# A change to a kernel

A Trainium2 kernel in Tile for eight cores. Each change is traced through the code before it is run; then its result is given, and at the end why.

## The inputs

From the reference program:

~~~python
kernel_name = 'mk_adaln_d1_jaxref_r4_eddf33'
~~~

The reference program's inputs, by name, type and shape, before any split over the cores:

~~~text
L0_attn_x: bfloat16 [16, 1024, 256]
L0_attn_q_w: bfloat16 [256, 256]
L0_attn_q_b: bfloat16 [256]
L0_attn_k_w: bfloat16 [256, 256]
L0_attn_k_b: bfloat16 [256]
L0_attn_v_w: bfloat16 [256, 256]
L0_attn_v_b: bfloat16 [256]
L0_attn_o_w: bfloat16 [256, 256]
L0_attn_o_b: bfloat16 [256]
L0_ffn_w_gate: bfloat16 [704, 256]
L0_ffn_w_up: bfloat16 [704, 256]
L0_ffn_w_down: bfloat16 [256, 704]
L0_c: bfloat16 [16, 256]
L0_wmod: bfloat16 [256, 1536]
~~~

## The kernel

This version passes the check below. Lines that stand in the diff are not repeated here, as marked.

~~~python
import numpy as np
import concourse.bass as bass
import concourse.tile as tile
from concourse import mybir
from contextlib import ExitStack
F32 = mybir.dt.float32
BF = mybir.dt.bfloat16
F16 = mybir.dt.float16
I32 = mybir.dt.int32
I16 = mybir.dt.int16
ACT = mybir.ActivationFunctionType
OP = mybir.AluOpType
X = mybir.AxisListType.X
D, H, HD, S, I = 256, 16, 16, 1024, 704
CR = 63
def input_shard_spec():
    ax = ("core_a", "core_b", "hbm")
    return {
        "L0_attn_x": (ax, None, None),
        "L0_c": (ax, None),
        "L0_ffn_w_gate": (ax, None),
        "L0_ffn_w_up": (ax, None),
        "L0_ffn_w_down": (ax, None),
    }
def _consts(nc):
    slopes = np.array([(2.0 ** -0.5) * (2.0 ** -0.5) ** i for i in range(H)], np.float32)
    pos = np.arange(S, dtype=np.float32)
    ali = slopes[:, None] * pos[None, :]
    hi = ali.astype(np.float16)
    lo = (ali - hi.astype(np.float32)).astype(np.float16)
    kaug = np.zeros((2, 2, 16, 8, 512), np.float16)
    qaug = np.zeros((2, 16, 8, 512), np.float16)
    for h in range(H):
        for c in range(2):
            kaug[c, h % 2, 0, h // 2] = hi[h, 512 * c:512 * c + 512]
            kaug[c, h % 2, 1, h // 2] = lo[h, 512 * c:512 * c + 512]
            kaug[c, h % 2, 15, h // 2] = 1.0
        qaug[h % 2, 0, h // 2] = 1.0
        qaug[h % 2, 1, h // 2] = 1.0
    p = np.arange(64)[:, None]
    f = np.arange(128)[None, :]
    B = -60000.0
    msk = np.stack([np.where(f > p, B, 0.0), np.where(f > p + 64, B, 0.0),
                    np.where(p > f, B, 0.0), np.where(p + 64 > f, B, 0.0)], 1)
    msk = np.concatenate([msk, msk], 0).astype(np.float16)
    i64 = np.concatenate([np.eye(64), np.eye(64)], 0).astype(np.float16)
    c = {}
    c["kaug"] = nc.inline_tensor(kaug, name="c_kaug")
    c["qaug"] = nc.inline_tensor(qaug, name="c_qaug")
    c["msk"] = nc.inline_tensor(msk, name="c_msk")
    c["i64"] = nc.inline_tensor(i64, name="c_i64")
    c["id32"] = nc.inline_tensor(np.eye(128, dtype=np.float32), name="c_id32")
    c["id16"] = nc.inline_tensor(np.eye(128, dtype=np.float16), name="c_id16")
    c["nid16"] = nc.inline_tensor((-np.eye(128)).astype(np.float16), name="c_nid16")
    return c
def kernel(tc, ins, outs):
    nc = tc.nc
    V, G, A, PE, SP = nc.vector, nc.gpsimd, nc.scalar, nc.tensor, nc.sync
    consts = _consts(nc)
    x_in, c_in = ins["L0_attn_x"], ins["L0_c"]
    out = outs[0]
    with ExitStack() as es:
# ... lines 63 to 72 stand in the diff
        SP.dma_start(cs[:], c_in[:, :])
        xs = []
        for b in range(2):
            xt = cp.tile([128, 8, D], BF, name=f"xt{b}")
            xs.append(xt)
        def load_x(b, q):
            SP.dma_start(xs[b][:, 4 * q:4 * q + 4, :], x_in[b, 512 * q:512 * q + 512, :].rearrange("(t p) f -> p t f", p=128))
        load_x(0, 0)
        wm = cp.tile([128, 2, 6 * D], BF, name="wm")
        A.dma_start(wm[:], ins["L0_wmod"].rearrange("(k p) f -> p k f", p=128))
        id32 = cp.tile([128, 128], F32, name="id32")
        id16 = cp.tile([128, 128], F16, name="id16")
        nid16 = cp.tile([128, 128], F16, name="nid16")
        msk = cp.tile([128, 4, 128], F16, name="msk")
        i64 = cp.tile([128, 64], F16, name="i64")
        A.dma_start(id32[:], consts["id32"][:, :])
        SP.dma_start(id16[:], consts["id16"][:, :])
        wns = {}
        for nm in ("k", "q", "v", "o"):
            wn = wp.tile([128, 2, D], BF, name="wn", bufs=3)
            (A if nm in "qk" else SP).dma_start(wn[:], ins[f"L0_attn_{nm}_w"].rearrange("(k p) f -> p k f", p=128))
            wns[nm] = wn
        bcol = cp.tile([128, 3, 2], BF, name="bcol")
        for i, nm in enumerate(("q", "k", "v")):
            SP.dma_start(bcol[:, i, :], ins[f"L0_attn_{nm}_b"].rearrange("(k p) -> p k", p=128))
        SP.dma_start(nid16[:], consts["nid16"][:, :])
        SP.dma_start(msk[:], consts["msk"][:, :, :])
        SP.dma_start(i64[:], consts["i64"][:, :])
        idb = cp.tile([128, 128], BF, name="idb")
        V.tensor_copy(idb[:], id16[:])
        zero = cp.tile([128, 136], F16, name="zero")
        V.memset(zero[:], 0.0)
        QA, KA, VA = {}, {}, {}
        def alloc_attn(b, c):
            qa = bp.tile([128, 8, 512], F16, name="QA", bufs=2)
            ka = bp.tile([128, 8, 512], F16, name="KA", bufs=3)
            va = bp.tile([128, 4, H, HD + 1], F16, name="VA", bufs=4)
            for j in range(2):
                SP.dma_start(qa[64 * j + 48:64 * j + 64, :, :], consts["qaug"][j, :, :, :])
                SP.dma_start(ka[64 * j + 48:64 * j + 64, :, :], consts["kaug"][c, j, :, :, :])
            G.memset(va[:, :, :, HD:HD + 1], 1.0)
            QA[b, c], KA[b, c], VA[b, c] = qa, ka, va
        ct = cp.tile([2, D], F32, name="ct")
        A.activation(ct[:], cs[:], ACT.Tanh, scale=0.5)
        V.scalar_tensor_tensor(ct[:], ct[:], 1.0, cs[:], op0=OP.add, op1=OP.mult)
        c2 = ct
        V.tensor_scalar(c2[:], ct[:], 128.0, None, op0=OP.mult)
        sT = cp.tile([128, 2, 2], F32, name="sT")
        p0 = ps([128, 2, 2])
        for k in range(2):
            PE.transpose(p0[:, k, :], c2[:, 128 * k:128 * k + 128], id32[0:2, 0:2])
        V.tensor_copy(sT[:], p0[:])
        sH = cp.tile([128, 2, 2], F16, name="sH")
        sL = cp.tile([128, 2, 2], F16, name="sL")
        V.tensor_copy(sH[:], sT[:])
        V.tensor_sub(sL[:], sT[:], sH[:])
        modT = cp.tile([128, 4, 2], F32, name="modT")
        for m in range(4):
            p0 = ps([128, 2])
            n = 0
            for k in range(2):
                for s_ in (sH, sL):
                    PE.matmul(p0[:], lhsT=wm[:, k, 128 * m:128 * m + 128], rhs=s_[:, k, :], start=n == 0, stop=n == 3)
                    n += 1
            V.tensor_scalar(modT[:, m, :], p0[:], 1.0 / 256, 1.0 if m >= 2 else 0.0, op0=OP.mult, op1=OP.add)
        ones = cp.tile([128, 128], F16, name="ones")
        V.memset(ones[:], 1.0)
        wT = {}
        def load_wT(nm):
            t = cp.tile([128, 2, D], BF, name=f"w{nm}T")
            p0 = ps([128, 2, D], BF)
            for k in range(2):
                for m in range(2):
                    PE.transpose(p0[:, k, 128 * m:128 * m + 128], wns[nm][:, m, 128 * k:128 * k + 128], idb[:])
            if nm == "q":
                A.activation(t[:], p0[:], ACT.Copy, scale=0.25)
            else:
                A.activation(t[:], p0[:], ACT.Copy)
            wT[nm] = t
        for nm in ("k", "q", "v"):
            load_wT(nm)
# ... lines 154 to 166 stand in the diff
            nb = wp.tile([128, 4], F32, name="lnb")
            V.tensor_scalar(v[:, :nt], mv[:, :nt, 1], 1e-5, None, op0=OP.add)
            V.tensor_scalar(y[:, :nt].bitcast(I32), v[:, :nt].bitcast(I32), 1, None, op0=OP.logical_shift_right)
            V.tensor_scalar(y[:, :nt].bitcast(I32), y[:, :nt].bitcast(I32), -1.0, float(0x5F3759DF), op0=OP.mult, op1=OP.add)
            for _ in range(3):
                V.tensor_tensor(a[:, :nt], y[:, :nt], y[:, :nt], op=OP.mult)
                V.scalar_tensor_tensor(a[:, :nt], a[:, :nt], -0.5, v[:, :nt], op0=OP.mult, op1=OP.mult)
# ... lines 174 to 222 stand in the diff
            mx = wp.tile([128, 2, 2, 4, W], F32, name=f"mx{c}")
            for g2 in range(2):
                g = 2 * gg + g2
                for t in range(4):
                    for cc in range(W):
# ... lines 228 to 234 stand in the diff
                            if last:
                                for u in range(2):
                                    PE.matmul(p0[:, nk - 128 + 64 * u:nk - 64 + 64 * u], lhsT=msk[o:o + 64, 2 + u, :], rhs=i64[o:o + 64, :],
                                              start=False, stop=u == 1, tile_position=(o, 0), skip_group_check=True)
                            V.tensor_reduce(mx[:, j, g2, t, cc:cc + 1], p0[:, :nk], axis=X, op=OP.max)
            m16 = wp.tile([128, 16], F16, name="m16")
            if c == 0:
                V.tensor_copy(m16[:], mx[:].rearrange("p j g t w -> p (j g t w)"))
            else:
                V.tensor_tensor(m16[:].rearrange("p (j g t) -> p j g t", j=2, g=2), mx[:, :, :, :, 0], mx[:, :, :, :, 1], op=OP.max)
            pT = ps([16, 128])
            PE.matmul(pT[:], lhsT=m16[:], rhs=nid16[:], start=True, stop=True)
            mT = wp.tile([16, 128], F16, name="mT")
# ... lines 248 to 326 stand in the diff
            wmine = cp.tile([128, NW], F16, name="wmine")
            G.memset(wmine[:], 0.0)
            for i, nm in enumerate(("gate", "up")):
# ... lines 330 to 356 stand in the diff
            sLB = cp.tile([128, 2, 2, 128], F16, name="sLB")
            sH32 = cp.tile([128, 2, 2], F32, name="sH32")
            sL32 = cp.tile([128, 2, 2], F32, name="sL32")
            G.tensor_copy(sH32[:], sH[:])
            G.tensor_copy(sL32[:], sL[:])
            for k in range(2):
                for b in range(2):
                    G.tensor_scalar(sHB[:, k, b, :], ones[:], sH32[:, k, b:b + 1], None, op0=OP.mult)
# ... lines 365 to 376 stand in the diff
                    elif nm == "cb":
                        A.activation(t[:], p0[:], ACT.Copy, scale=1.0 / 256, bias=1.0)
                    else:
                        sg = wp.tile([128, D], F32, name="sg", bufs=1)
                        mg = wp.tile([128, D], F32, name="mg", bufs=1)
                        A.activation(t[:], p0[:], ACT.Copy, scale=1.0 / 256)
                        V.tensor_scalar(sg[:], t[:], 0.0, 2.0, op0=OP.is_ge, op1=OP.mult)
                        V.scalar_tensor_tensor(mg[:], t[:], -1.0, t[:], op0=OP.mult, op1=OP.max)
# ... lines 385 to 391 stand in the diff
            V.memset(one1[:], 1.0)
# ... lines 393 to 398 stand in the diff
                PE.matmul(pbo[:], lhsT=bvB[:, k, :], rhs=wT["o"][:, k, :], start=False, stop=k == 1)
            for b in range(2):
# ... lines 401 to 406 stand in the diff
                for k in range(2):
                    w32 = wp.tile([128, D], F32, name="w32", bufs=1)
                    G.tensor_tensor(w32[:], wT["o"][:, k, :], rowmod["ga", b][:], op=OP.mult)
# ... lines 410 to 505 stand in the diff
~~~

## The check

Each version is built for the chip and then run in the instruction-level simulator with its race detector on. The run must end, and the outputs must be finite and agree with the reference within bounds. A version can fail by a data race, a semaphore race, a deadlock, NaN or inf, wrong values, a read of memory that it has not written, or a refusal by the build. The simulator fills memory that was never written with NaN and refuses most reads of bytes that still belong to an earlier tile. Tile gives a tile its slot at its first write; tiles of one tag take their slots in the order in which the code first writes them, while other ready work may be reordered; a deadlock over slots is found when the kernel is built.

## Change 1, to the kernel above

~~~diff
--- before.py
+++ after.py
@@ -63,10 +63,11 @@
         cp = es.enter_context(tc.sbuf_pool(name="const", bufs=1))
         bp = es.enter_context(tc.sbuf_pool(name="batch", bufs=2))
         wp = es.enter_context(tc.sbuf_pool(name="work", bufs=2))
-        pp = es.enter_context(tc.sbuf_pool(name="pexp", bufs=5))
-        stp = es.enter_context(tc.psum_pool(name="st", bufs=2))
+        pp = es.enter_context(tc.sbuf_pool(name="pexp", bufs=10))
+        stp = es.enter_context(tc.psum_pool(name="st", bufs=3))
         op = es.enter_context(tc.psum_pool(name="acc", bufs=1))
-        mp = es.enter_context(tc.psum_pool(name="misc", bufs=3))
+        xp = es.enter_context(tc.psum_pool(name="mxp", bufs=2))
+        mp = es.enter_context(tc.psum_pool(name="misc", bufs=2))
         def ps(shape, dt=F32):
             return mp.tile(shape, dt, name="mps", tag="mps")
         cs = cp.tile([2, D], BF, name="cs")
@@ -154,13 +155,12 @@
         bc32 = cp.tile([128, 3, 2], F32, name="bc32")
         V.tensor_copy(bc32[:], bcol[:])
         V.tensor_scalar(bc32[:, 0, :], bcol[:, 0, :], 0.25, None, op0=OP.mult)
-        def ln_stats(tiles):
-            nt = len(tiles)
-            mv = wp.tile([128, 4, 2], F32, name="mv")
-            for i, t in enumerate(tiles):
+        def ln_acc(mv, tiles, a, e):
+            for i in range(a, e):
                 st6 = wp.tile([128, 6], F32, name="st6", bufs=4)
-                V.bn_stats(st6[:], t)
+                V.bn_stats(st6[:], tiles[i])
                 V.bn_aggr(mv[:, i, :], st6[:])
+        def ln_fin(mv, nt):
             v = wp.tile([128, 4], F32, name="lnv")
             y = wp.tile([128, 4], F32, name="lny")
             a = wp.tile([128, 4], F32, name="lna")
@@ -174,49 +174,114 @@
                 V.scalar_tensor_tensor(y[:, :nt], a[:, :nt], 1.5, y[:, :nt], op0=OP.add, op1=OP.mult)
             V.scalar_tensor_tensor(nb[:, :nt], mv[:, :nt, 0], -1.0, y[:, :nt], op0=OP.mult, op1=OP.mult)
             return y, nb
-        def stage_qkv(b, hf):
-            alloc_attn(b, hf)
+        qk_ready = set()
+        used = [0, 0]
+        def acq(k=0):
+            while used[k] >= 2:
+                yield
+            used[k] += 1
+        def rel(k=0):
+            used[k] -= 1
+        def qkv(b, hf):
             sc = nc.dram_tensor(f"sc{b}{hf}", [2, 2, 256, 512], F16)
-            r, nb = ln_stats([xs[b][:, 4 * hf + t, :] for t in range(4)])
+            tl = [xs[b][:, 4 * hf + t, :] for t in range(4)]
+            mv = wp.tile([128, 4, 2], F32, name="mv")
+            ln_acc(mv, tl, 0, 2)
+            yield
+            ln_acc(mv, tl, 2, 4)
+            yield
+            r, nb = ln_fin(mv, 4)
             hH = bp.tile([128, 2, 512], F16, name="hH")
             hL = bp.tile([128, 2, 512], F16, name="hL")
-            n = wp.tile([128, 4, D], F32, name="h2")
+            n = wp.tile([128, 4, D], F32, name="h2", bufs=1)
             for t in range(4):
-                G.tensor_scalar(n[:, t, :], xs[b][:, 4 * hf + t, :], r[:, t:t + 1], nb[:, t:t + 1], op0=OP.mult, op1=OP.add)
+                G.tensor_scalar(n[:, t, :], tl[t], r[:, t:t + 1], nb[:, t:t + 1], op0=OP.mult, op1=OP.add)
+            yield
+            yield
             for k in range(2):
+                yield from acq()
                 p0 = ps([128, 512])
                 for t in range(4):
                     PE.transpose(p0[:, 128 * t:128 * t + 128], n[:, t, 128 * k:128 * k + 128], id32[:])
+                yield
                 h32 = wp.tile([128, 512], F32, name="h32")
                 A.activation(h32[:], p0[:], ACT.Identity, bias=modT[:, k, b:b + 1], scale=modT[:, 2 + k, b:b + 1])
+                rel()
                 V.tensor_copy(hH[:, k, :], h32[:])
                 G.tensor_sub(hL[:, k, :], h32[:], hH[:, k, :])
+                yield
+            alloc_attn(b, hf)
             for nm, dst, i in (("k", KA[b, hf], 1), ("q", QA[b, hf], 0)):
                 for m in range(2):
                     hi = wp.tile([128, 512], F16, name="hi", bufs=3)
                     lo = wp.tile([128, 512], F16, name="lo", bufs=3)
+                    yield from acq()
                     p0 = ps([128, 512])
                     nn = 0
-                    for k in range(2):
-                        for s_ in (hH, hL):
+                    for s_ in (hH, hL):
+                        for k in range(2):
                             PE.matmul(p0[:], lhsT=wT[nm][:, k, 128 * m:128 * m + 128], rhs=s_[:, k, :], start=nn == 0, stop=nn == 3)
                             nn += 1
+                    yield
                     bias = bc32[:, i, m:m + 1]
                     A.activation(hi[:], p0[:], ACT.Identity, bias=bias)
                     V.scalar_tensor_tensor(lo[:], p0[:], bias, hi[:], op0=OP.add, op1=OP.subtract)
+                    rel()
                     SP.dma_start(sc[i, 0, 128 * m:128 * m + 128, :], hi[:])
                     SP.dma_start(sc[i, 1, 128 * m:128 * m + 128, :], lo[:])
+                    yield
                 for s_, w in enumerate((0, 1, 0) if nm == "k" else (0, 0, 1)):
                     for j in range(2):
                         SP.dma_start(dst[64 * j + 16 * s_:64 * j + 16 * s_ + 16, :, :],
                                      sc[i, w, :, :].rearrange("(g j d) c -> j d g c", j=2, d=16)[j])
             for t2 in range(2):
+                yield from acq()
                 p0 = ps([128, 2, D])
                 for t in range(2):
                     for k in range(2):
                         o = 128 * (2 * t2 + t)
                         PE.matmul(p0[:, t, :], lhsT=hH[:, k, o:o + 128], rhs=wT["v"][:, k, :], start=k == 0, stop=k == 1)
+                yield
                 A.activation(VA[b, hf][:, 2 * t2:2 * t2 + 2, :, 0:HD], p0[:].rearrange("p t (h d) -> p t h d", d=HD), ACT.Copy)
+                rel()
+                yield
+            qk_ready.add((b, hf))
+        def max_ops(b, c, g):
+            qa = QA[b, c]
+            W = c + 1
+            mx = wp.tile([128, 2, 4, W], F32, name=f"mx{c}", bufs=4)
+            out_ = []
+            def op(t, cc):
+                nk = 512 if cc < c else 128 * (t + 1)
+                last = cc == c
+                pj = [xp.tile([128, 512], F32, name="xps") for j in range(2)]
+                for j in range(2):
+                    o = 64 * j
+                    PE.matmul(pj[j][:, :nk], lhsT=qa[o:o + CR, g, 128 * t:128 * t + 128], rhs=KA[b, cc][o:o + CR, g, 0:nk],
+                              start=True, stop=not last, tile_position=(o, 0), skip_group_check=True)
+                if last:
+                    for u in range(2):
+                        for j in range(2):
+                            o = 64 * j
+                            PE.matmul(pj[j][:, nk - 128 + 64 * u:nk - 64 + 64 * u], lhsT=msk[o:o + 64, 2 + u, :], rhs=i64[o:o + 64, :],
+                                      start=False, stop=u == 1, tile_position=(o, 0), skip_group_check=True)
+                for j in range(2):
+                    V.tensor_reduce(mx[:, j, t, cc:cc + 1], pj[j][:, :nk], axis=X, op=OP.max)
+            def fin0():
+                m16 = wp.tile([128, 8], F16, name="m16")
+                if W == 1:
+                    V.tensor_copy(m16[:], mx[:].rearrange("p j t w -> p (j t w)"))
+                else:
+                    V.tensor_tensor(m16[:].rearrange("p (j t) -> p j t", j=2), mx[:, :, :, 0], mx[:, :, :, 1], op=OP.max)
+                return m16
+            def fin1(m16):
+                pT = xp.tile([8, 128], F32, name="xps")
+                PE.matmul(pT[:], lhsT=m16[:], rhs=nid16[:], start=True, stop=True)
+                mT = wp.tile([8, 128], F16, name="mT")
+                V.tensor_copy(mT[:], pT[:])
+                for j in range(2):
+                    SP.dma_start(qa[64 * j + CR:64 * j + CR + 1, g, :], mT[4 * j:4 * j + 4, :])
+            return [(op, t, cc) for t in range(4) for cc in range(W)], fin0, fin1
         def stage_max(b, c, gg):
             qa = QA[b, c]
             W = c + 1
@@ -228,7 +293,7 @@
                         nk = 512 if cc < c else 128 * (t + 1)
                         for j in range(2):
                             o = 64 * j
-                            p0 = ps([128, 512])
+                            p0 = xp.tile([128, 512], F32, name="xps")
                             last = cc == c
                             PE.matmul(p0[:, :nk], lhsT=qa[o:o + CR, g, 128 * t:128 * t + 128], rhs=KA[b, cc][o:o + CR, g, 0:nk],
                                       start=True, stop=not last, tile_position=(o, 0), skip_group_check=True)
@@ -248,79 +313,88 @@
             V.tensor_copy(mT[:], pT[:])
             for j in range(2):
                 SP.dma_start(qa[64 * j + CR:64 * j + CR + 1, 2 * gg:2 * gg + 2, :], mT[8 * j:8 * j + 8, :])
-        def stage_attn(b, c, g, Ab):
+        Os, Ps, Abs = {}, {}, {}
+        def qk_exp(b, c, g, kt):
             qa = QA[b, c]
-            O = op.tile([128, 4, 2, HD + 1], F32, name="O")
-            PE.matmul(O[:].rearrange("p a b c -> p (a b c)"), lhsT=zero[:, 0:128], rhs=zero[:, 0:136], start=True, stop=False, skip_group_check=True)
-            for kt in range(4 * c + 4):
-                q0 = max(0, 128 * kt - 512 * c)
-                n = 512 - q0
-                ka = KA[b, kt // 4]
-                kc = 128 * (kt % 4)
-                st = stp.tile([128, 2, 512], F32, name="sps")
-                for j in range(2):
-                    o = 64 * j
-                    PE.matmul(st[:, j, :n], lhsT=ka[o:o + 64, g, kc:kc + 128], rhs=qa[o:o + 64, g, q0:512],
-                              start=True, stop=kt < 4 * c, tile_position=(o, 0), skip_group_check=True)
-                if kt >= 4 * c:
-                    for u in range(2):
-                        for j in range(2):
-                            o = 64 * j
-                            PE.matmul(st[:, j, 64 * u:64 * u + 64], lhsT=msk[o:o + 64, u, :], rhs=i64[o:o + 64, :], start=False,
-                                      stop=u == 1, tile_position=(o, 0), skip_group_check=True)
-                P = pp.tile([128, 2, 512], BF, name="P")
-                A.activation(P[:, :, :n], st[:, :, :n], ACT.Exp)
-                for j in range(2):
-                    for qt in range(q0 // 128, 4):
-                        off = 128 * qt - q0
-                        PE.matmul(O[:, qt, j, :], lhsT=P[:, j, off:off + 128], rhs=VA[b, kt // 4][:, kt % 4, 2 * g + j, :],
-                                  start=False, stop=kt == 4 * c + qt, skip_group_check=True)
-            R = wp.tile([128, 4, 2], F32, name="R")
-            V.reciprocal(R[:], O[:, :, :, HD])
-            V.tensor_tensor(Ab[:, :, 32 * g:32 * g + 32].rearrange("p t (j d) -> p t j d", j=2), O[:, :, :, 0:HD],
-                            R[:].unsqueeze(3).broadcast_to([128, 4, 2, HD]), op=OP.mult)
-        Abs = {}
-        def attention(b, c):
-            Ab = bp.tile([128, 4, D], F16, name="Ab")
-            Abs[b, c] = Ab
-            stage_max(b, c, 0)
-            for gg in range(4):
-                if gg < 3:
-                    stage_max(b, c, gg + 1)
-                for g2 in range(2):
-                    stage_attn(b, c, 2 * gg + g2, Ab)
+            q0 = max(0, 128 * kt - 512 * c)
+            n = 512 - q0
+            ka = KA[b, kt // 4]
+            kc = 128 * (kt % 4)
+            sts = [stp.tile([128, 512], F32, name="sps") for j in range(2)]
+            for j in range(2):
+                o = 64 * j
+                PE.matmul(sts[j][:, :n], lhsT=ka[o:o + 64, g, kc:kc + 128], rhs=qa[o:o + 64, g, q0:512],
+                          start=True, stop=kt < 4 * c, tile_position=(o, 0), skip_group_check=True)
+            if kt >= 4 * c:
+                for u in range(2):
+                    for j in range(2):
+                        o = 64 * j
+                        PE.matmul(sts[j][:, 64 * u:64 * u + 64], lhsT=msk[o:o + 64, u, :], rhs=i64[o:o + 64, :], start=False,
+                                  stop=u == 1, tile_position=(o, 0), skip_group_check=True)
+            pj = []
+            for j in range(2):
+                P = pp.tile([128, 512], BF, name="P")
+                A.activation(P[:, :n], sts[j][:, :n], ACT.Exp)
+                pj.append(P)
+            Ps[b, c, g, kt] = pj
+        def pv(b, c, g, kt):
+            q0 = max(0, 128 * kt - 512 * c)
+            if kt == 0:
+                O = op.tile([128, 4, 2, HD + 1], F32, name="O")
+                Os[b, c, g] = O
+                PE.matmul(O[:].rearrange("p a b c -> p (a b c)"), lhsT=zero[:, 0:128], rhs=zero[:, 0:136], start=True, stop=False, skip_group_check=True)
+            O = Os[b, c, g]
+            pj = Ps.pop((b, c, g, kt))
+            for j in range(2):
+                for qt in range(q0 // 128, 4):
+                    off = 128 * qt - q0
+                    PE.matmul(O[:, qt, j, :], lhsT=pj[j][:, off:off + 128], rhs=VA[b, kt // 4][:, kt % 4, 2 * g + j, :],
+                              start=False, stop=kt == 4 * c + qt, skip_group_check=True)
+            if kt == 4 * c + 3:
+                Ab = Abs[b, c]
+                R = wp.tile([128, 4, 2], F32, name="R")
+                V.reciprocal(R[:], O[:, :, :, HD])
+                V.tensor_tensor(Ab[:, :, 32 * g:32 * g + 32].rearrange("p t (j d) -> p t j d", j=2), O[:, :, :, 0:HD],
+                                R[:].unsqueeze(3).broadcast_to([128, 4, 2, HD]), op=OP.mult)
         C22 = float(2 ** 22)
         def quant32(src, dst, P, nb):
-            mx = wp.tile([128, 64], F32, name="qmx")
-            rs = wp.tile([128, 64], F32, name="qrs")
+            mx = wp.tile([128, 44], F32, name="qmx", bufs=3)
+            rs = wp.tile([128, 44], F32, name="qrs", bufs=3)
             V.tensor_reduce(mx[:P, :nb], src, axis=X, op=OP.max, apply_absolute_value=True)
             V.tensor_scalar(mx[:P, :nb], mx[:P, :nb], 1.0 / 6.0, 1e-12, op0=OP.mult, op1=OP.max)
             V.reciprocal(rs[:P, :nb], mx[:P, :nb])
             V.tensor_scalar(rs[:P, :nb], rs[:P, :nb], 1.0 - 2.0 ** -22, None, op0=OP.mult)
-            y = wp.tile([128, 64, 16], F32, name="qy", bufs=1)
-            m = wp.tile([128, 64, 16], F32, name="qm", bufs=1)
-            q = wp.tile([128, 64, 16], F16, name="qq", bufs=1)
+            y = wp.tile([128, 44, 16], F32, name="qy")
+            m = wp.tile([128, 44, 16], F32, name="qm")
+            q = wp.tile([128, 44, 16], F16, name="qq")
             G.tensor_tensor(y[:P, :nb], src, rs[:P, :nb].unsqueeze(2).broadcast_to([P, nb, 16]), op=OP.mult)
+            yield
+            yield
             V.tensor_scalar(m[:P, :nb].bitcast(I32), y[:P, :nb].bitcast(I32), 0x7F800000, None, op0=OP.bitwise_and)
             V.tensor_scalar(m[:P, :nb], m[:P, :nb], 1.0, 1.5 * C22, op0=OP.max, op1=OP.mult)
             V.tensor_tensor(y[:P, :nb], y[:P, :nb], m[:P, :nb], op=OP.add)
             V.tensor_tensor(q[:P, :nb], y[:P, :nb], m[:P, :nb], op=OP.subtract)
             G.tensor_tensor(dst, q[:P, :nb], mx[:P, :nb].unsqueeze(2).broadcast_to([P, nb, 16]), op=OP.mult)
+            yield
+            yield
         def quant16(src, dst, nb):
-            mx = wp.tile([128, 48], F32, name="hmx")
-            rs = wp.tile([128, 48], F32, name="hrs")
-            ms = wp.tile([128, 48], F32, name="hms")
+            mx = wp.tile([128, 44], F32, name="hmx", bufs=3)
+            rs = wp.tile([128, 44], F32, name="hrs", bufs=3)
             V.tensor_reduce(mx[:, :nb], src, axis=X, op=OP.max, apply_absolute_value=True)
             V.tensor_scalar(mx[:, :nb], mx[:, :nb], 1.0 / 6.0, 1e-12, op0=OP.mult, op1=OP.max)
             V.reciprocal(rs[:, :nb], mx[:, :nb])
-            y = wp.tile([128, 44, 16], F16, name="hy")
+            y = wp.tile([128, 44, 16], F16, name="hy", bufs=3)
             m = wp.tile([128, 44, 16], F16, name="hm")
             G.tensor_tensor(y[:, :nb], src, rs[:, :nb].unsqueeze(2).broadcast_to([128, nb, 16]), op=OP.mult)
+            yield
+            yield
             V.tensor_scalar(m[:, :nb].bitcast(I16), y[:, :nb].bitcast(I16), 0x7C00, None, op0=OP.bitwise_and)
             V.tensor_scalar(m[:, :nb], m[:, :nb], 1.0, 768.0, op0=OP.max, op1=OP.mult)
             V.tensor_tensor(y[:, :nb], y[:, :nb], m[:, :nb], op=OP.add)
             V.tensor_tensor(y[:, :nb], y[:, :nb], m[:, :nb], op=OP.subtract)
             G.tensor_tensor(dst, y[:, :nb], mx[:, :nb].unsqueeze(2).broadcast_to([128, nb, 16]), op=OP.mult)
+            yield
+            yield
         NW = 2 * 88 * 2 + 6 * 32
         wall = cp.tile([128, 8, NW], F16, name="wall")
         def ffn_weights():
@@ -330,27 +404,43 @@
                 wn = wp.tile([88, D], BF, name="fwn")
                 SP.dma_start(wn[:], ins[f"L0_ffn_w_{nm}"][:, :])
                 wq = wp.tile([88, D], F16, name="fwq")
-                quant32(wn[:].rearrange("p (a e) -> p a e", e=16), wq[:].rearrange("p (a e) -> p a e", e=16), 88, 16)
+                yield from quant32(wn[:].rearrange("p (a e) -> p a e", e=16), wq[:].rearrange("p (a e) -> p a e", e=16), 88, 16)
+                yield from acq()
                 p0 = ps([128, 2, 88], F16)
                 for k in range(2):
                     PE.transpose(p0[:, k, :], wq[:, 128 * k:128 * k + 128], id16[:88, :88])
+                yield
                 V.tensor_copy(wmine[:, 176 * i:176 * i + 176], p0[:].rearrange("p k n -> p (k n)"))
+                rel()
+                yield
             wn = wp.tile([32, I], BF, name="fwn2", bufs=1)
             SP.dma_start(wn[:], ins["L0_ffn_w_down"][:, :])
             wq = wp.tile([32, I], F16, name="fwq2", bufs=1)
-            quant32(wn[:].rearrange("p (a e) -> p a e", e=16), wq[:].rearrange("p (a e) -> p a e", e=16), 32, 44)
+            yield from quant32(wn[:].rearrange("p (a e) -> p a e", e=16), wq[:].rearrange("p (a e) -> p a e", e=16), 32, 44)
+            yield from acq()
             p0 = ps([128, 6, 32], F16)
             for k in range(6):
                 P = 128 if k < 5 else 64
                 PE.transpose(p0[:P, k, :], wq[:, 128 * k:128 * k + P], id16[:32, :32])
+            yield
             V.tensor_copy(wmine[:, 352:352 + 160], p0[:, 0:5, :].rearrange("p k n -> p (k n)"))
             V.tensor_copy(wmine[:64, 512:544], p0[:64, 5, :])
-            with tc.collective(replica_groups=[list(range(8))], shared_outs=[wall[:]], sems=1) as cc:
-                (recv,) = cc.sems
-                cc.remote_dma_broadcast_einops(wall[:], wmine[:], remote_sem=recv, repeat="R p f -> S p R f")
-                cc.wait_inc(recv, 16, acquire=[wall[:]])
-        def w_gu(i, k, c):
-            return wall[:, 4 * c:4 * c + 4, 176 * i + 88 * k:176 * i + 88 * k + 88]
+            rel()
+            yield
+            stack = ExitStack()
+            cc = stack.enter_context(tc.collective(replica_groups=[list(range(8))], shared_outs=[wall[:]], sems=1))
+            (recv,) = cc.sems
+            yield
+            cc.remote_dma_broadcast_einops(wall[:], wmine[:], remote_sem=recv, repeat="R p f -> S p R f")
+            for _ in range(12):
+                yield
+            cc.wait_inc(recv, 16, acquire=[wall[:]])
+            stack.close()
+            wall_ok[0] = True
+            yield
+        wall_ok = [False]
+        def w_gu(i, k, q):
+            return wall[:, 2 * q:2 * q + 2, 176 * i + 88 * k:176 * i + 88 * k + 88]
         rowmod, woG, boG = {}, [], []
         def rowmods():
             sHB = cp.tile([128, 2, 2, 128], F16, name="sHB")
@@ -365,12 +455,14 @@
                     G.tensor_scalar(sLB[:, k, b, :], ones[:], sL32[:, k, b:b + 1], None, op0=OP.mult)
             for b in range(2):
                 for sec, nm in ((2, "ga"), (3, "sb"), (4, "cb"), (5, "gb")):
+                    yield from acq()
                     p0 = ps([128, D])
                     n = 0
                     for k in range(2):
                         for s_ in (sHB, sLB):
                             PE.matmul(p0[:], lhsT=s_[:, k, b, :], rhs=wm[:, k, D * sec:D * sec + D], start=n == 0, stop=n == 3)
                             n += 1
+                    yield
                     t = cp.tile([128, D], F32, name=f"{nm}{b}")
                     if nm == "sb":
                         A.activation(t[:], p0[:], ACT.Copy, scale=1.0 / 256)
@@ -385,7 +477,11 @@
                         V.tensor_scalar(mg[:], mg[:], 0.25, None, op0=OP.max)
                         V.scalar_tensor_tensor(t[:], sg[:], -1.0, mg[:], op0=OP.add, op1=OP.mult)
                     rowmod[nm, b] = t
+                    rel()
+                    yield
+            yield from acq()
             load_wT("o")
+            rel()
             obr = cp.tile([1, D], BF, name="obr")
             SP.dma_start(obr[:], ins["L0_attn_o_b"][:].unsqueeze(0))
             one1 = cp.tile([1, 128], BF, name="one1")
@@ -393,6 +489,7 @@
             bvB = cp.tile([128, 2, 128], BF, name="bvB")
             for k in range(2):
                 G.tensor_scalar(bvB[:, k, :], ones[:], bc32[:, 2, k:k + 1], None, op0=OP.mult)
+            yield from acq()
             pbo = ps([128, D])
             PE.matmul(pbo[:], lhsT=one1[:], rhs=obr[:], start=True, stop=False)
             for k in range(2):
@@ -401,6 +498,8 @@
                 t = cp.tile([128, D], F32, name=f"boG{b}")
                 V.tensor_tensor(t[:], pbo[:], rowmod["ga", b][:], op=OP.mult)
                 boG.append(t)
+            rel()
+            yield
             for b in range(2):
                 hi = cp.tile([128, 2, D], F16, name=f"woH{b}")
                 lo = cp.tile([128, 2, D], F16, name=f"woL{b}")
@@ -410,96 +509,220 @@
                     V.tensor_copy(hi[:, k, :], w32[:])
                     G.tensor_sub(lo[:, k, :], w32[:], hi[:, k, :])
                 woG.append((hi, lo))
-        def bc4(t, n):
+                yield
+        def bcn(t, n):
             return t[:].unsqueeze(1).broadcast_to([128, n, D])
-        def stage_ffn(b, c, splits):
+        def ffn(b, c, t0, n, pa=None, bk=0):
+            pa = pa or ps
             Ab = Abs[b, c]
-            x1 = bp.tile([128, 4, D], F32, name="x1")
-            G.tensor_tensor(x1[:], xs[b][:, 4 * c:4 * c + 4, :], bc4(boG[b], 4), op=OP.add)
-            aT = bp.tile([128, 4, 2, 128], F16, name="aT")
-            pT = ps([128, 4, 2, 128], F16)
-            for t in range(4):
+            x1 = bp.tile([128, 2, D], F32, name="x1", bufs=4)
+            G.tensor_tensor(x1[:, :n, :], xs[b][:, 4 * c + t0:4 * c + t0 + n, :], bcn(boG[b], n), op=OP.add)
+            yield from acq(bk)
+            pT = pa([128, 2, 2, 128], F16)
+            for t in range(n):
                 for k in range(2):
-                    PE.transpose(pT[:, t, k, :], Ab[:, t, 128 * k:128 * k + 128], id16[:])
-            A.activation(aT[:], pT[:], ACT.Copy)
-            for t2 in range(2):
-                p0 = ps([128, 2, D])
-                for t in range(2):
-                    n = 0
-                    for k in range(2):
-                        for w in woG[b]:
-                            PE.matmul(p0[:, t, :], lhsT=aT[:, 2 * t2 + t, k, :], rhs=w[:, k, :], start=n == 0, stop=n == 3)
-                            n += 1
-                V.tensor_tensor(x1[:, 2 * t2:2 * t2 + 2, :], p0[:], x1[:, 2 * t2:2 * t2 + 2, :], op=OP.add)
-            r, nb = ln_stats([x1[:, t, :] for t in range(4)])
-            h2 = wp.tile([128, 4, D], F32, name="h2")
-            for t in range(4):
+                    PE.transpose(pT[:, t, k, :], Ab[:, t0 + t, 128 * k:128 * k + 128], id16[:])
+            yield
+            aT = bp.tile([128, 2, 2, 128], F16, name="aT")
+            A.activation(aT[:, :n], pT[:, :n], ACT.Copy)
+            rel(bk)
+            yield
+            yield from acq(bk)
+            p0 = pa([128, 2, D])
+            for t in range(n):
+                i = 0
+                for k in range(2):
+                    for w in woG[b]:
+                        PE.matmul(p0[:, t, :], lhsT=aT[:, t, k, :], rhs=w[:, k, :], start=i == 0, stop=i == 3)
+                        i += 1
+            yield
+            V.tensor_tensor(x1[:, :n, :], p0[:, :n, :], x1[:, :n, :], op=OP.add)
+            rel(bk)
+            mv = wp.tile([128, 4, 2], F32, name="mv")
+            ln_acc(mv, [x1[:, t, :] for t in range(n)], 0, n)
+            yield
+            r, nb = ln_fin(mv, n)
+            h2 = wp.tile([128, 2, D], F32, name="hx", bufs=3)
+            for t in range(n):
                 G.tensor_scalar(h2[:, t, :], x1[:, t, :], r[:, t:t + 1], nb[:, t:t + 1], op0=OP.mult, op1=OP.add)
-            G.tensor_tensor(h2[:], h2[:], bc4(rowmod["cb", b], 4), op=OP.mult)
-            G.tensor_tensor(h2[:], h2[:], bc4(rowmod["sb", b], 4), op=OP.add)
-            xq = wp.tile([128, 4, D], F16, name="xq")
-            quant32(h2[:].rearrange("p t (a e) -> p (t a) e", e=16), xq[:].rearrange("p t (a e) -> p (t a) e", e=16), 128, 64)
-            pT = ps([128, 4, 2, 128], F16)
-            for t in range(4):
+            G.tensor_tensor(h2[:, :n], h2[:, :n], bcn(rowmod["cb", b], n), op=OP.mult)
+            G.tensor_tensor(h2[:, :n], h2[:, :n], bcn(rowmod["sb", b], n), op=OP.add)
+            yield
+            yield
+            yield
+            xq = wp.tile([128, 2, D], F16, name="xq")
+            yield from quant32(h2[:, :n].rearrange("p t (a e) -> p (t a) e", e=16), xq[:, :n].rearrange("p t (a e) -> p (t a) e", e=16), 128, 16 * n)
+            yield from acq(bk)
+            pT = pa([128, 2, 2, 128], F16)
+            for t in range(n):
                 for k in range(2):
                     PE.transpose(pT[:, t, k, :], xq[:, t, 128 * k:128 * k + 128], id16[:])
-            xT = bp.tile([128, 4, 2, 128], F16, name="xT")
-            A.activation(xT[:], pT[:], ACT.Copy)
-            t0 = 0
-            for ns in splits:
-                ym = bp.tile([128, ns, D], BF, name="ym")
-                for tt in range(ns):
-                    t = t0 + tt
-                    hh = wp.tile([128, I], F16, name="hh")
-                    for cc in range(2):
-                        sl = slice(352 * cc, 352 * cc + 352)
-                        pg, pu = ps([128, 352]), ps([128, 352])
-                        for i, p_ in enumerate((pg, pu)):
-                            for k in range(2):
-                                PE.matmul(p_[:].rearrange("p (r n) -> p r n", r=4), lhsT=xT[:, t, k, :], rhs=w_gu(i, k, cc), start=k == 0, stop=k == 1)
-                        th = wp.tile([128, 352], F32, name="th")
-                        A.activation(th[:], pg[:], ACT.Tanh, scale=0.5)
-                        V.scalar_tensor_tensor(th[:], th[:], 1.0, pg[:], op0=OP.add, op1=OP.mult)
-                        V.tensor_tensor(hh[:, sl], th[:], pu[:], op=OP.mult)
-                    hq = wp.tile([128, I], F16, name="hq")
-                    quant16(hh[:].rearrange("p (a e) -> p a e", e=16), hq[:].rearrange("p (a e) -> p a e", e=16), 44)
-                    pT2 = ps([128, 6, 128], F16)
-                    for k in range(6):
-                        P = 128 if k < 5 else 64
-                        PE.transpose(pT2[:P, k, :], hq[:, 128 * k:128 * k + P], id16[:])
-                    hT = wp.tile([128, 6, 128], F16, name="hT")
-                    A.activation(hT[:, 0:5, :], pT2[:, 0:5, :], ACT.Copy)
-                    V.tensor_copy(hT[:64, 5, :], pT2[:64, 5, :])
-                    p0 = ps([128, D])
-                    for k in range(6):
-                        P = 128 if k < 5 else 64
-                        PE.matmul(p0[:].rearrange("p (r n) -> p r n", r=8), lhsT=hT[:P, k, :], rhs=wall[:P, :, 352 + 32 * k:384 + 32 * k], start=k == 0, stop=k == 5)
-                    y0 = wp.tile([128, D], F32, name="y0")
-                    V.scalar_tensor_tensor(y0[:], p0[:], 0.5, rowmod["gb", b][:], op0=OP.mult, op1=OP.mult)
-                    G.tensor_tensor(ym[:, tt, :], y0[:], x1[:, t, :], op=OP.add)
+            yield
+            xT = bp.tile([128, 2, 2, 128], F16, name="xT")
+            A.activation(xT[:, :n], pT[:, :n], ACT.Copy)
+            rel(bk)
+            yield
+            ym = bp.tile([128, 2, D], BF, name="ym", bufs=4)
+            yms[b, c, t0] = ym
+            hhs = {}
+            def gu(t):
+                hh = wp.tile([128, I], F16, name="hh", bufs=4)
+                hhs[t] = hh
+                for q in range(4):
+                    yield from acq(bk)
+                    pg = pa([128, 2, 176])
+                    for i in range(2):
+                        for k in range(2):
+                            PE.matmul(pg[:, i, :].rearrange("p (r n) -> p r n", r=2), lhsT=xT[:, t, k, :], rhs=w_gu(i, k, q), start=k == 0, stop=k == 1)
+                    yield
+                    th = wp.tile([128, 176], F32, name="th")
+                    A.activation(th[:], pg[:, 0, :], ACT.Tanh, scale=0.5)
+                    V.scalar_tensor_tensor(th[:], th[:], 1.0, pg[:, 0, :], op0=OP.add, op1=OP.mult)
+                    V.tensor_tensor(hh[:, 176 * q:176 * q + 176], th[:], pg[:, 1, :], op=OP.mult)
+                    rel(bk)
+                    yield
+            def rest(t):
+                hq = wp.tile([128, I], F16, name="hq")
+                yield from quant16(hhs[t][:].rearrange("p (a e) -> p a e", e=16), hq[:].rearrange("p (a e) -> p a e", e=16), 44)
+                yield from acq(bk)
+                pT2 = pa([128, 6, 128], F16)
+                for k in range(6):
+                    P = 128 if k < 5 else 64
+                    PE.transpose(pT2[:P, k, :], hq[:, 128 * k:128 * k + P], id16[:])
+                yield
+                hT = wp.tile([128, 6, 128], F16, name="hT")
+                A.activation(hT[:, 0:5, :], pT2[:, 0:5, :], ACT.Copy)
+                V.tensor_copy(hT[:64, 5, :], pT2[:64, 5, :])
+                rel(bk)
+                yield
+                yield from acq(bk)
+                p0 = pa([128, D])
+                for k in range(6):
+                    P = 128 if k < 5 else 64
+                    PE.matmul(p0[:].rearrange("p (r n) -> p r n", r=8), lhsT=hT[:P, k, :], rhs=wall[:P, :, 352 + 32 * k:384 + 32 * k], start=k == 0, stop=k == 5)
+                yield
+                y0 = wp.tile([128, D], F32, name="y0")
+                V.scalar_tensor_tensor(y0[:], p0[:], 0.5, rowmod["gb", b][:], op0=OP.mult, op1=OP.mult)
+                rel(bk)
+                G.tensor_tensor(ym[:, t, :], y0[:], x1[:, t, :], op=OP.add)
+            yield from gu(0)
+            if n == 1:
+                yield from rest(0)
+            else:
+                a, e = gu(1), rest(0)
+                while a or e:
+                    if a and next(a, 1):
+                        a = None
+                    if e and next(e, 1):
+                        e = None
+                    yield
+                yield from rest(1)
+            ready.append((b, c, t0, n))
+        yms, ready = {}, []
+        def gathers():
+            while True:
+                if not ready:
+                    yield
+                    continue
+                b, c, t0, ns = ready.pop(0)
+                ym = yms[b, c, t0]
                 every = nc.dram_tensor(f"ev{b}{c}{t0}", [8, 128, ns * D], BF)
-                with tc.collective(replica_groups=[list(range(8))], shared_outs=[every[:, :, :]], sems=1) as cc:
-                    (recv,) = cc.sems
-                    cc.remote_dma_broadcast_einops(every[:, :, :], ym[:].rearrange("p t f -> p (t f)"), remote_sem=recv, repeat="R p f -> S R p f")
-                    cc.wait_inc(recv, 16, acquire=[every[:, :, :]])
+                stack = ExitStack()
+                cc = stack.enter_context(tc.collective(replica_groups=[list(range(8))], shared_outs=[every[:, :, :]], sems=1))
+                (recv,) = cc.sems
+                yield
+                cc.remote_dma_broadcast_einops(every[:, :, :], ym[:, :ns, :].rearrange("p t f -> p (t f)"), remote_sem=recv, repeat="R p f -> S R p f")
+                for _ in range(10 if not tail[0] else 0):
+                    yield
+                cc.wait_inc(recv, 16, acquire=[every[:, :, :]])
+                stack.close()
                 r0 = 512 * c + 128 * t0
                 for r in range(8):
                     SP.dma_start(out[2 * r + b, r0:r0 + 128 * ns, :].rearrange("(t p) f -> p t f", p=128), every[r, :, :].rearrange("p (t f) -> p t f", f=D))
-                t0 += ns
-        stage_qkv(0, 0)
+                yield
+        tail = [False]
+        def run(*gens):
+            for g_ in gens:
+                yield from g_
+        def waitfor(cond):
+            while not cond():
+                yield
+        def lazy(f, *a):
+            yield from f(*a)
+        steps = [(b, c, g, kt) for b in range(2) for c in range(2) for g in range(8) for kt in range(4 * c + 4)]
+        first = {}
+        for i, (b, c, g, kt) in enumerate(steps):
+            if kt == 0:
+                first[b, c, g] = i
+        LAT = 5
         load_x(0, 1)
-        attention(0, 0)
-        stage_qkv(0, 1)
+        for _ in qkv(0, 0):
+            pass
         load_x(1, 0)
         load_x(1, 1)
-        ffn_weights()
-        attention(0, 1)
-        rowmods()
-        stage_qkv(1, 0)
-        stage_qkv(1, 1)
-        attention(1, 0)
-        stage_ffn(0, 0, (4,))
-        attention(1, 1)
-        stage_ffn(0, 1, (4,))
-        stage_ffn(1, 0, (4,))
-        stage_ffn(1, 1, (2, 2))
+        done_chunks = set()
+        att = lambda b, c: (lambda: (b, c) in done_chunks)
+        streams = [
+            run(qkv(0, 1), waitfor(lambda: len(woG) == 2 and wall_ok[0]), waitfor(att(0, 0)), lazy(ffn, 0, 0, 0, 2), waitfor(att(0, 1)), lazy(qkv, 1, 1),
+                lazy(ffn, 0, 1, 0, 2), waitfor(att(1, 0)), lazy(ffn, 1, 0, 0, 2)),
+            run(rowmods(), ffn_weights(), waitfor(att(0, 0)), lazy(qkv, 1, 0), lazy(ffn, 0, 0, 2, 2), waitfor(att(0, 1)),
+                lazy(ffn, 0, 1, 2, 2), waitfor(att(1, 0)), lazy(ffn, 1, 0, 2, 2)),
+            gathers(),
+        ]
+        maxq = []
+        groups = [(b, c, g) for b in range(2) for c in range(2) for g in range(8)]
+        gi = [0]
+        pend1 = []
+        def pull_group():
+            b, c, g = groups[gi[0]]
+            gi[0] += 1
+            ops, fin0, fin1 = max_ops(b, c, g)
+            ln, S0 = 4 * c + 4, first[b, c, g]
+            for k, o in enumerate(ops):
+                maxq.append([S0 - LAT - ln + (k + 1) * ln / len(ops), o, (fin0, fin1) if k == len(ops) - 1 else None])
+        def do_max(i):
+            while pend1:
+                f, m16 = pend1.pop(0)
+                f(m16)
+            while True:
+                if not maxq:
+                    if gi[0] == len(groups) or groups[gi[0]][:2] not in QA or groups[gi[0]][:2] not in qk_ready:
+                        return
+                    pull_group()
+                if maxq[0][0] > i:
+                    return
+                _, (f, t, cc), fin = maxq.pop(0)
+                f(t, cc)
+                if fin:
+                    pend1.append((fin[1], fin[0]()))
+        with tc.manual_schedule(engines={mybir.EngineType.PE, mybir.EngineType.Activation, mybir.EngineType.DVE, mybir.EngineType.Pool}):
+            do_max(-1)
+            do_max(-1)
+            prev = None
+            for i, st_ in enumerate(steps):
+                b, c, g, kt = st_
+                if g == 0 and kt == 0:
+                    Abs[b, c] = bp.tile([128, 4, D], F16, name="Ab")
+                qk_exp(*st_)
+                do_max(i)
+                if prev:
+                    pv(*prev)
+                    if prev[2:] == (7, 4 * prev[1] + 3):
+                        done_chunks.add(prev[:2])
+                prev = st_
+                for g_ in streams if i % 2 else (streams[1], streams[0], streams[2]):
+                    next(g_, None)
+            pv(*prev)
+            done_chunks.add((1, 1))
+            tail[0] = True
+            def pax(shape, dt=F32):
+                return xp.tile(shape, dt, name="xps")
+            ts = [ffn(1, 1, 0, 1), ffn(1, 1, 1, 1, pax, 1), ffn(1, 1, 2, 1), ffn(1, 1, 3, 1, pax, 1)]
+            live = streams[:2] + ts
+            for k in range(400):
+                live = [g_ for g_ in live if next(g_, 1) is None]
+                next(streams[2])
+                if not live and not ready:
+                    break
+            for k in range(3):
+                next(streams[2])
~~~

### Trace

1. The diff in order.
 - Pools: `pexp` 5→10; `st` 2→3; new PSUM pool `mxp` with bufs=2; `misc` 3→2.
 - `ln_stats` is split into `ln_acc` (`bn_stats`, `bn_aggr` into `mv`) and `ln_fin` (reads `mv`).
 - `stage_qkv` becomes the generator `qkv`; `acq`/`rel` count PSUM slots through `used`.
 - `max_ops` is added, with `xps`, `mx{c}` bufs=4, `m16`, `mT`; `stage_max` stays, uncalled.
 - `stage_attn` is split into `qk_exp` (two one-bank `sps` tiles, two `P`) and `pv` (`O`).
 - `quant32`, `quant16`, `ffn_weights` and `rowmods` become generators. The collective is opened through an `ExitStack`.
 - `ffn` takes one or two tiles: `x1` bufs=4, `hx` bufs=3, `aT`/`xT` bufs=2, `mv` bufs=2, `hh`/`ym` bufs=4.
 - `gathers` is added, and a driver under `tc.manual_schedule` for PE, Activation, DVE and Pool, ending in a tail of four `ffn` generators.

2. PSUM space. `sps` [128,512] F32 is 2048 bytes, one bank: 3 banks. `O` is 4·2·17·4 = 544 bytes: 1. `xps`: 2. `mps`: largest [128,2,D] F32 = 2048 bytes: 2. The sum is 8 of 8, so it fits exactly.

3. SBUF growth. `P` goes from 5·2048 to 10·1024 bytes; `x1` from 2·4096 to 4·2048; `qy` from one 4096 to two 2816. `KA`, `QA` and `VA` are unchanged. Growth is small.

4. Row tiles in PSUM. Do matmuls at `tile_position` (0,0) and (64,0) write one bank? In `qk_exp`, `sts[0]` and `sts[1]` are separate tiles, and so are `pj[0]` and `pj[1]` in `max_ops`. The Trainium skill's PSUM page makes a shared bank between row tiles the hazard; separate tiles close it.

5. `sps` with 3 slots. Step 0 takes slots 0 and 1; step 1 takes 2 and then 0, which waits for step 0's first `ACT.Exp`, already emitted. `P`: two per step, `pv` one step behind, so four live of ten. `O` has one slot: the zeroing matmul of the next group comes after the `reciprocal` and `tensor_tensor` of the last. These orders can all advance.

6. `mps` and `acq`. Each `ps` in a generator follows `acq`, and `rel` follows the last emitted reader: in `qkv` after `V.scalar_tensor_tensor(lo...)`, in `gu` after the `hh` product, in `rowmods` after both `boG`. `pbo` and `load_wT("o")` are covered. At most two are outstanding.

7. Maximum before use. Group (0,0,0) has 4 ops at positions −8, −7, −6, −5, all ≤ −1, so the first `do_max(-1)` emits them and the second emits `fin1`. Hence row CR is written before `qk_exp` of step 0. For (0,1), S0=32 and `qkv(0,1)` has about 20 yields, inside 27. For (1,1), S0=128 and `qkv(1,1)` starts after about step 97, ending near 117. Contention may delay it, but about ten steps remain.

8. Reuse of `KA` (3) and `QA` (2). `qkv(1,0)` waits for `att(0,0)`, `qkv(1,1)` for `att(0,1)`, so the readers of the replaced tiles are already emitted. `h2` bufs=1 is used by `qkv` only, and (1,0) is well ahead of (1,1). `Ab` (2): the first write of (1,0) near step 99 waits for transposes of `ffn(0,0,...)` emitted near steps 55 and 75.

9. Two streams during the main loop. At most two `ffn`/`qkv` hold `mv`, which has 2 slots from `wp`'s bufs=2. `hx` holds at most two of three. `hh` holds at most four of four. No shortage appears while only two streams run.

10. The tail: `ts = [ffn(1, 1, 0, 1), ffn(1, 1, 1, 1, pax, 1), ffn(1, 1, 2, 1), ffn(1, 1, 3, 1, pax, 1)]`, advanced once each per round by `live = [g_ for g_ in live if next(g_, 1) is None]`. Do four fit the tags? Suppose both streams are done.
 - Round 1: each writes `x1` (4 of 4) and takes a slot; `used` becomes [2,2], no `acq` yields, and all four emit `pT`.
 - Round 2: four `aT` in two slots. Activation's write for `ts[2]` waits for PE's round-3 matmul of `ts[0]`, on another engine, whose own `aT` is ready. That can advance.
 - Round 3: `rel` has freed the slots, so all four take `p0` without yielding.
 - Round 4: all four run `mv = wp.tile([128, 4, 2], F32, name="mv")` and `ln_acc`, which emits `V.bn_aggr(mv[:, i, :], st6[:])`.
 - Round 5: all four run `ln_fin`, the first reader of `mv`.

11. `mv` in that order. On DVE the order is aggr(0), aggr(1), aggr(2), aggr(3), fin(0), and so on. aggr(2) is the first write of the third `mv`, so it needs the slot of `ts[0]` or `ts[1]`. Those slots are released only after `V.scalar_tensor_tensor(nb[:, :nt], mv[:, :nt, 0], ...)` in fin(0) or fin(1), later on the same engine. DVE is in the `manual_schedule` set, so its order is as written, and aggr(2) waits for an instruction behind it. That is a cycle over slots.

12. Does a late stream break the lockstep? If one stream is still inside `ffn(1,0,...)`, its `x1` is live until the last `G.tensor_tensor(ym[:, t, :], y0[:], x1[:, t, :], ...)`. With the four of `ts` that makes five `x1` for four slots. The fifth first write is on Pool, ahead of that last read on Pool: the same kind of cycle. Both streams live make six. A stream that delays only `ts[2]` at `acq` still leaves `ts[0]`, `ts[1]`, `ts[3]` together, three `mv` for two slots. Each arrangement blocks.

13. `hx`, with bufs=3, repeats the pattern: four `G.tensor_scalar(h2...)` in round 5, while the first `hx` is last read by Pool's `G.tensor_tensor(y...)` in `quant32`, rounds later.

14. Remaining places. `wait_inc` waits for 16 on a semaphore of its own collective. `next(streams[2])` never ends, since `gathers` loops for ever. Operands stay legal: Pool reads no PSUM, and PSUM writes by DVE or Activation are absent. No race or unwritten read was found.

15. Weighing. The slot shortage in the tail follows on each stream timing considered, and would be met while the kernel is built, before any value is computed. The remaining doubt is how strictly `manual_schedule`, whose body is not printed, holds DVE and Pool to the written order; if it let `ln_fin` pass a blocked `bn_aggr`, the tail could advance. The forecast is a deadlock over the slots of `mv`, or of `x1` if a stream is late.

Verdict before the run: it deadlocks (chance of passing: 30 in 100).

### Result

The version deadlocked.

~~~text
concourse.bass_interp.DeadlockException: Deadlock detected!
Tile mv_7669 (needed by I-7672, InstBNStatsAggregate from kernel.py::162) is waiting for a slot of tag 'mv' (without tag= or offset=, a tile's tag is its name) of pool 'work' (bufs=2); all of that tag's slots are held by mv_7659, mv_7664.
If the tiles on a line above must be live at the same time, raise bufs= for their tag or give some of them another tag.
Core 0, ins I-7673, InstTensorTensor from kernel.py::539 deadlocked waiting for instruction I-7672, InstBNStatsAggregate from kernel.py::162 to start in instruction I-7673
Core 0, ins I-7676, InstBNStats from kernel.py::161 deadlocked waiting for instruction I-7673, InstTensorTensor from kernel.py::539 to complete in instruction I-7676
Core 0, ins I-7677, InstBNStatsAggregate from kernel.py::162 deadlocked waiting for instruction I-7676, InstBNStats from kernel.py::161 to complete in instruction I-7677
Core 0, ins I-7677, InstBNStatsAggregate from kernel.py::162 deadlocked waiting for instruction I-7672, InstBNStatsAggregate from kernel.py::162 to start in instruction I-7677
Core 0, ins I-7682, InstTensorScalarPtr from kernel.py::168 deadlocked waiting for instruction I-7677, InstBNStatsAggregate from kernel.py::162 to start in instruction I-7682
Core 0, ins I-7683, InstTensorScalarPtr from kernel.py::169 deadlocked waiting for instruction I-7682, InstTensorScalarPtr from kernel.py::168 to complete in instruction I-7683
Core 0, ins I-7684, InstTensorScalarPtr from kernel.py::170 deadlocked waiting for instruction I-7683, InstTensorScalarPtr from kernel.py::169 to complete in instruction I-7684
Core 0, ins I-7685, InstTensorTensor from kernel.py::172 deadlocked waiting for instruction I-7684, InstTensorScalarPtr from kernel.py::170 to complete in instruction I-7685
Core 0, ins I-7686, InstTensorScalarPtr from kernel.py::173 deadlocked waiting for instruction I-7682, InstTensorScalarPtr from kernel.py::168 to complete in instruction I-7686
[cut]
~~~

## Trying a fix

Step 11 found this fault: I-7672, a `V.bn_aggr` at kernel.py::162, needs mv_7669 while mv_7659 and mv_7664 fill `mv`'s two slots, and `ln_fin`'s I-7682 stands behind it. Chaining the tail in pairs also removes step 13's `hx` shortage without more SBUF.

~~~diff
--- before.py
+++ after.py
@@ -718,5 +718,5 @@
             def pax(shape, dt=F32):
                 return xp.tile(shape, dt, name="xps")
-            ts = [ffn(1, 1, 0, 1), ffn(1, 1, 1, 1, pax, 1), ffn(1, 1, 2, 1), ffn(1, 1, 3, 1, pax, 1)]
+            ts = [run(ffn(1, 1, 0, 1), ffn(1, 1, 2, 1)), run(ffn(1, 1, 1, 1, pax, 1), ffn(1, 1, 3, 1, pax, 1))]
             live = streams[:2] + ts
             for k in range(400):
~~~

With two live `ffn` generators, `mv` needs 2 of 2 slots, `hx` 2 of 3 and `x1` 2 of 4, and each PSUM pool serves one generator. Each chain yields about 56 times, well below 400 rounds. No tile grows. The remaining risk is a fault that the deadlock hid: the `n=1` views, the gathers in the tail, or a race or wrong value in the rewritten main loop. None was found in the printed lines, so a pass is likelier than not. Chance of passing: 73 in 100.

The patched version passed the check.

The run confirms that two chains of two `ffn` generators, one live in each chain at a time, fit and meet the check; the patched version was not run on a chip. It does not test four generators with larger tags, nor a late stream. The patch cures the shortage and gives up the overlap of four tail generators, keeping two. In the forecast, "each PSUM pool serves one generator" is false: only `misc` and `mxp` serve the tail's generators, while `st` and `acc` serve neither.

## Why change 1 failed

The rule comes from the message and the code: under `manual_schedule` the DVE keeps the written order, so the release of a slot must not stand behind the write that needs it. Before the change, `ln_stats` both wrote `mv` and read it for the last time, and returned only `y` and `nb`. Each release therefore came before the next write. After the change a `yield` stands between `ln_acc` and `ln_fin`, so four tail generators write `mv` before the first of them reads it.

On a chip. The build stops while the instructions are being ordered, so no program exists and nothing reaches a chip.

The trace in hindsight. Steps 10 and 11 decided it. Step 14 is false in "`wait_inc` waits for 16": the call only declares the gain, and later accesses to the acquired buffer wait.

The result settles the doubt of step 15: the instructions behind the third aggregate were held in written order. It also favours step 10's case over the late-stream case of step 12, since `mv` is reported and not `x1`. Step 13's shortage, four `hx` for three slots, was not reached in the failing run. The patched version has two generators in `ts`, so two `hx` there, and no run tested the `hx` count with four. Step 8's steps 55 and 75 are estimates.

To carry over. When straight-line code is split into generators advanced in lockstep under a manual schedule, count for every tag how many tiles the generators write before the first one emits its last read, and compare that with `bufs`, above all where the number of live generators grows, as in a tail. A count above `bufs` deadlocks only where the last accesses of the tiles that hold the slots stand behind the waiting write, on the same engine or through a chain of waits. The four `aT` in two slots of step 10 can advance, because their last reads are on PE, which does not need the waiting write of Activation first.
